# A change to a kernel

A Trainium2 kernel in raw Bass. Each change is traced through the code before it is run; then its result is given, and at the end why.

## The inputs

From the reference program:

~~~python
kernel_name = 'mk_flamingo_gated_d1_seqx_r2_970b48'
~~~

The reference program's inputs, by name, type and shape:

~~~text
x: float32 [2, 2048, 512]
ctx_1024: float32 [2, 77, 512]
mask_BxSxS2_ik0: int32 [2, 2048, 77]
g_xattn: float32 [1]
g_ffn: float32 [1]
L0_xattn_Wq: float32 [512, 512]
L0_xattn_bq: float32 [512]
L0_xattn_Wk: float32 [512, 512]
L0_xattn_bk: float32 [512]
L0_xattn_Wv: float32 [512, 512]
L0_xattn_bv: float32 [512]
L0_xattn_Wo: float32 [512, 512]
L0_xattn_bo: float32 [512]
L0_ffn_gate_w: float32 [8, 512]
L0_ffn_w1: float32 [8, 512, 2048]
L0_ffn_w2: float32 [8, 2048, 512]
~~~

## The kernel

This version passes the check below. Parts that the changes do not touch are left out, as marked.

~~~python
from contextlib import ExitStack
import numpy as np
import concourse.bass as bass
from concourse import mybir
F32 = mybir.dt.float32
F32R = mybir.dt.float32r
BF16 = mybir.dt.bfloat16
I32 = mybir.dt.int32
U32 = mybir.dt.uint32
ALU = mybir.AluOpType
ACT = mybir.ActivationFunctionType
AX = mybir.AxisListType
P = 128
BANK = 512
EPS = 1e-5
MASKED = -1.0e30
BITS = 30
BITS_PER_STEP = 3
CANDS = 2 ** BITS_PER_STEP - 1
STEPS = BITS // BITS_PER_STEP
def wait(eng, sem, value):
    if not isinstance(value, int) or value > 0:
        eng.wait_ge(sem, value)
class Tally:
    def __init__(self, sem):
        self.sem, self.n = sem, 0
    def mark(self, ins):
        ins.then_inc(self.sem, 1)
        self.n += 1
        return self.n
def flamingo_layer(nc, x, ctx_in, mask, g_xattn, g_ffn, Wq, bq, Wk, bk, Wv, bv, Wo, bo, gate_w, w1, w2, out):
    B, S, D = x.shape
    J = ctx_in.shape[1]
    E, _, F = w1.shape
    CAP = 2 * S // E
    KD = D // P
    KF = F // P
    TB = S // P
    NT = B * TB
    Q = 4
    NQ = NT // Q
    QB = NQ // B
    NC = CAP // P
    G = B * E
    BJ = B * J
    JE = J + E
    NV = 5
    SCALE = float(D) ** -0.5
# ... lines 49 to 52 left out
    xn_rows = [nc.dram_tensor(f"xn_rows{b}", [S, D], F32, kind="Internal").ap() for b in range(B)]
# ... lines 54 to 58 left out
    with whole:
        def sem(name):
            return whole.enter_context(nc.semaphore(name))
        def keep(name, shape, dt):
            return whole.enter_context(nc.sbuf_tensor(name, shape, dt))
        bank = [whole.enter_context(nc.psum_tensor(f"bank{i}", [P, BANK], F32)) for i in range(8)]
# ... lines 65 to 73 left out
        def choice(name, dt, shape=(P, TB, E)):
            return chooser.enter_context(nc.sbuf_tensor(name, list(shape), dt))
# ... lines 76 to 106 left out
        def first(name, shape, dt, stack=early):
            return stack.enter_context(nc.sbuf_tensor(name, shape, dt))
# ... lines 109 to 181 left out
        dve_own = sem("dve_own")
# ... lines 183 to 193 left out
        routed = sem("routed")
        added = sem("added")
        logit_out = sem("logit_out")
        x1_out = [sem(f"x1_out{i}") for i in range(2)]
        xn_out = [sem(f"xn_out{i}") for i in range(2)]
# ... lines 199 to 244 left out
        BC = 3 * KD
        needs_in = {"cols": (0, 5 * 16), "ctx": (1, 16), "turn_k": (2, 16), "qk": (3, 16), "turn_v": (4, 16),
                    "turn_o": (5, 16)}
        def wait_evacuated(eng, n):
            eng.wait_ge(prep_act, n // 2 + 1)
            if n >= 1:
                eng.wait_ge(prep_dve, (n + 1) // 2)
        def prep_pe(pe):
            pe.wait_ge(consts, 1)
            for n, (name, i, after) in enumerate(steps):
                bk = bank[n % 2]
                if name in needs_in:
                    which, value = needs_in[name]
# ... lines 258 to 312 left out
        def prep_out(eng, mine, is_act):
            def copy(dst, src, scale=None, bias=None):
                if is_act:
                    if bias is not None:
                        return eng.activation(dst, src, ACT.Identity, bias=bias)
                    return eng.activation(dst, src, ACT.Copy, scale=1.0 if scale is None else scale)
                if bias is not None:
                    return eng.tensor_scalar(dst, src, bias, None, ALU.add)
                if scale is not None:
                    return eng.tensor_scalar(dst, src, scale, None, ALU.mult)
                return eng.tensor_copy(dst, src)
            for n, (name, i, _) in enumerate(steps):
                if (n % 2 == 0) != is_act:
                    continue
                bk = bank[n % 2]
                eng.wait_ge(prep_full, n + 1)
                if name == "cols":
                    last = copy(cols[:, :], bk[:, 0:BC + KD * E])
                elif name == "ctx":
                    last = copy(ctxT[:, :, i, :], bk[:, 0:KD * J].rearrange("p (k j) -> p k j", k=KD))
                elif name == "turn_k":
                    last = copy(wkT[:, i, :], bk[:, :])
                elif name == "turn_v":
                    last = copy(wvT[:, i, :], bk[:, :])
                elif name == "turn_o":
                    last = copy(woT[:, i, :], bk[:, :])
                elif name in ("kT", "vT"):
                    eng.wait_ge(prep_act, 1)
                    for h in range(2):
                        c = 2 * i + h
                        at = c + (0 if name == "kT" else KD)
                        last = copy((kT if name == "kT" else vT)[:, c, :], bk[:, h * BJ:(h + 1) * BJ],
                                    bias=cols[:, at:at + 1])
                elif name == "cb":
                    last = copy(cb[:, :, :].rearrange("p b j -> p (b j)"), bk[:, 0:BJ], scale=SCALE)
                elif name == "qk":
                    for h in range(2):
                        last = copy(qkg[:, 2 * i + h, :, 0:J],
                                    bk[:, h * BJ:(h + 1) * BJ].rearrange("p (b j) -> p b j", b=B), scale=SCALE)
                    if not is_act:
                        eng.wait_ge(prep_act, 1)
                        for b in range(B):
                            last = copy(qkg[:, :, b, J:JE], cols[:, BC:BC + KD * E].rearrange("p (k e) -> p k e", k=KD))
                elif name == "mean":
                    eng.wait_ge(prep_act, 6)
                    eng.wait_ge(prep_dve, 6)
                    last = eng.tensor_tensor(qkc[:, :, :, :].rearrange("p k b j -> p k (b j)"),
                                             qkg[:, :, :, :].rearrange("p k b j -> p k (b j)"),
                                             bk[:, 0:B * JE].unsqueeze(1).to_broadcast([P, KD, B * JE]), ALU.subtract)
                elif name == "vo":
                    eng.wait_ge(gates_done, 1)
                    eng.wait_ge(consts, 3)
                    eng.tensor_tensor(vo[0:J, i, :], bk[0:J, :], bo_all[:, :], ALU.add).then_inc(vo_sum, 1)
                    eng.wait_ge(vo_sum, i + 1)
                    last = eng.tensor_scalar(vo[0:J, i, :], vo[0:J, i, :], gates[0:J, 0:1], None, ALU.mult)
                elif name == "voT":
                    last = copy(voT[:, :, i, :], bk[:, 0:KD * J].rearrange("p (k j) -> p k j", k=KD))
                elif name == "vg":
                    last = copy(vg[0:J, :, :], bk[0:J, 0:B * E].rearrange("p (b e) -> p b e", b=B))
                last.then_inc(mine, 1)
        turns = []
        for it in range(NQ + 1):
            turns += [("x", it, i) for i in range(Q) if it < NQ]
            turns += [("e", it - 1, 0)] if it >= 1 else []
            turns += [("s", it, 0)] if it < NQ else []
        turn_at = {t: n for n, t in enumerate(turns)}
        T_BANKS = (2, 3, 4)
        O_BANKS = (bank[0], bank[1])
        SC_BANK, VG_BANK, CHOICE_BANK = bank[5], bank[6], bank[7]
        CHOOSE_FROM, PLACES = QB + 1, 4
        def turn_bank(turn):
            return bank[T_BANKS[turn_at[turn] % 3]]
        def pe_bank_free(pe, turn):
            wait(pe, turn_out, turn_at[turn] - 2)
        def attention_pe(pe, between):
            for it in range(NQ + 1):
                q = it
                if q < NQ:
                    pe.wait_ge(x_in[q % 3], 16 * (q // 3 + 1))
                    for i in range(Q):
                        pe_bank_free(pe, ("x", q, i))
                        for k in range(KD):
                            last = pe.transpose(turn_bank(("x", q, i))[:, k * P:(k + 1) * P],
                                                x_s[:, q % 3, i, k * P:(k + 1) * P], ident[:, :])
                        last.then_inc(turned, 1)
                        if i == 1:
                            between(it - 1, 2)
                else:
                    between(it - 1, 2)
                q = it - 1
                if q >= 0:
                    pe.wait_ge(exped, q + 1)
                    pe_bank_free(pe, ("e", q, 0))
                    for i in range(Q):
                        last = pe.transpose(turn_bank(("e", q, 0))[0:J, i * P:(i + 1) * P], ex[:, q % 2, i, :],
                                            ident[:, :])
                    last.then_inc(turned, 1)
                between(it - 1, 3)
                q = it
                if q < NQ:
                    b = q // QB
                    if q == 0:
                        wait_evacuated(pe, 13)
                    pe_bank_free(pe, ("s", q, 0))
                    pe.wait_ge(turn_out, turn_at["x", q, Q - 1] + 1)
                    for k in range(KD):
                        last = pe.matmul(turn_bank(("s", q, 0))[0:JE, :], qkc[:, k, b, :], xT[:, q % 2, k, :],
                                         start=(k == 0), stop=(k == KD - 1))
                        if k == 1:
                            between(it, 0)
                    last.then_inc(turned, 1)
                else:
                    between(it, 0)
                between(it, 1)
                for i in range(Q):
                    q = it - 1
                    if q >= 0:
                        b = q // QB
                        if i == 0:
                            if q == 0:
                                wait_evacuated(pe, len(steps) - 1)
                            pe.wait_ge(turn_out, turn_at["e", q, 0] + 1)
                            wait(pe, logit_out, q)
                        n = Q * q + i
                        wait(pe, added, n - 1)
                        pe.matmul(O_BANKS[n % 2][:, :], eT[:, q % 2, i * P:(i + 1) * P], vo[:, b, :],
                                  start=True, stop=True).then_inc(weighed, 1)
                        last = pe.matmul(VG_BANK[:, i * E:(i + 1) * E], eT[:, q % 2, i * P:(i + 1) * P], vg[:, b, :],
                                         start=True, stop=True)
                        if i == Q - 1:
                            last.then_inc(routed, 1)
                    q = it
                    if i == 0 and q < NQ:
                        pe.wait_ge(turn_out, turn_at["s", q, 0] + 1)
                        wait(pe, sc_ready, q)
                        for t in range(Q):
                            last = pe.transpose(SC_BANK[:, t * JE:(t + 1) * JE], sT[:, q % 2, t * P:(t + 1) * P],
                                                ident[0:JE, 0:JE])
                        last.then_inc(scored, 1)
# ... lines 452 to 454 left out
            def sums(q):
                act.wait_ge(x_in[q % 3], 16 * (q // 3 + 1))
                wait(act, stats1, q)
                for i in range(Q):
                    last = act.activation(spare[:, i, :], x_s[:, q % 3, i, :], ACT.Copy,
                                          accum_out=xsum[:, q % 2, i:i + 1])
                last.then_inc(x_summed, 1)
                act.wait_ge(x_summed, q + 1)
                act.activation(xmean[:, q % 2, :], xsum[:, q % 2, :], ACT.Copy, scale=-1.0 / D).then_inc(mean_ready, 1)
            def squares(q):
                act.wait_ge(mean_ready, q + 1)
                wait(act, normed1, q - 1)
                for i in range(Q):
                    last = act.activation(spare[:, i, :], x_s[:, q % 3, i, :], ACT.Square,
                                          bias=xmean[:, q % 2, i:i + 1], accum_out=xvar[:, q % 2, i:i + 1])
                last.then_inc(stats1, 1)
# ... lines 471 to 483 left out
                    act.wait_ge(turned, turn_at["e", q, 0] + 1)
                    wait(act, routed, q - 1)
                    act.wait_ge(consts, 3)
                    act.activation(eT[0:J, q % 2, :], turn_bank(("e", q, 0))[0:J, :], ACT.Copy).then_inc(turn_out, 1)
                if it == NQ:
                    for f in range(2):
                        weight_high_act(act, 0, f)
                q = it
                if q < NQ:
                    squares(q)
                    act.wait_ge(turned, turn_at["s", q, 0] + 1)
                    wait(act, scored, q - 1)
                    act.activation(sT[:, q % 2, :], turn_bank(("s", q, 0))[0:JE, :], ACT.Copy).then_inc(turn_out, 1)
                    if q + 1 < NQ:
                        sums(q + 1)
                    act.wait_ge(smax_ready, q + 1)
                    if q >= 2:
                        act.wait_ge(turned, turn_at["e", q - 2, 0] + 1)
                        act.wait_ge(added, Q * (q - 1))
                    for i in range(Q):
                        last = act.activation(ex[:, q % 2, i, :], sc[:, q % 2, i, :], ACT.Exp,
                                              bias=smaxn[:, q % 2, i:i + 1], accum_out=rsum[:, q % 2, i:i + 1])
                    last.then_inc(exped, 1)
                if it == CHOOSE_FROM:
                    choice_act(act, 0)
        def attention_pool(pool):
            own = Tally(pool_own)
            def first_deviations(q):
                s = q % 2
                pool.wait_ge(stats1, q + 1)
                own.mark(pool.tensor_scalar(norm1[:, s, 0, :], xvar[:, s, :], 1.0 / D, EPS, ALU.mult, ALU.add))
                pool.wait_ge(pool_own, own.n)
                pool.tensor_tensor(norm1[:, s, 1, :], norm1[:, s, 0, :], powers[:, :], ALU.pow).then_inc(normed1, 1)
            def second_deviations(q):
                mv, nm, s = mv2, norm2, q % 2
                own.mark(pool.tensor_scalar(nm[:, s, 0, :], mv[:, s, :, 1], EPS, None, ALU.add))
                own.mark(pool.tensor_scalar(nm[:, s, 1, :], mv[:, s, :, 0], -1.0, None, ALU.mult))
                pool.wait_ge(pool_own, own.n)
                pool.tensor_tensor(nm[:, s, 2, :], nm[:, s, 0, :], powers[:, :], ALU.pow).then_inc(deviated2, 1)
                pool.wait_ge(deviated2, q + 1)
                own.mark(pool.tensor_tensor(nm[:, s, 3, :], nm[:, s, 1, :], nm[:, s, 2, :], ALU.mult))
                pool.wait_ge(pool_own, own.n)
            def mask_biases(q):
                if q == 0:
                    pool.wait_ge(mask_in, 16)
                    pool.wait_ge(prep_dve, 5)
                wait(pool, sc_ready, q - 1)
                wait(pool, mask_ready, q)
                own.mark(pool.tensor_scalar(mflag[:, :, :], mask_i[:, Q * q:Q * q + Q, :], 0.0, MASKED,
                                            ALU.is_equal, ALU.mult))
                pool.wait_ge(pool_own, own.n)
                pool.tensor_tensor(mbias[:, q % 2, :, :], mflag[:, :, :],
                                   cb[:, q // QB, :].unsqueeze(1).to_broadcast([P, Q, J]), ALU.add)\
                    .then_inc(mask_ready, 1)
            mask_biases(0)
            first_deviations(0)
            for it in range(NQ + 1):
                if it + 1 < NQ:
                    mask_biases(it + 1)
                if it == NQ:
                    for f in range(2):
                        weight_low_pool(pool, 0, f)
                if it == 0:
                    first_deviations(1)
                q = it - 1
                if q >= 0:
                    pool.wait_ge(stats2, q + 1)
                    if q >= 2:
                        pool.wait_ge(logit_out, q - 1)
                        pool.wait_ge(xn_out[q % 2], 16 * (q // 2))
                    second_deviations(q)
                    for i in range(Q):
                        if i == Q // 2 and it + 1 < NQ:
                            first_deviations(it + 1)
                        pool.tensor_scalar(xn2[:, q % 2, i, :], x1[:, q % 2, i, :], norm2[:, q % 2, 2, i:i + 1],
                                           norm2[:, q % 2, 3, i:i + 1], ALU.mult, ALU.add).then_inc(normed2, 1)
        def attention_dve(dve, own, between):
            def step(ins):
                own.mark(ins)
                dve.wait_ge(dve_own, own.n)
            def logits_out(q):
                s = q % 2
                dve.wait_ge(routed, q + 1)
                step(dve.tensor_tensor(lg1[:, 0, :, :], VG_BANK[:, 0:Q * E].rearrange("p (i e) -> p i e", i=Q),
                                       rinv[:, s, :].unsqueeze(2).to_broadcast([P, Q, E]), ALU.mult))
                step(dve.tensor_tensor(lg1[:, 1, :, :], lg1[:, 0, :, :], xg1[:, s, :, :], ALU.add))
                dve.wait_ge(deviated2, q + 1)
                dve.tensor_tensor(logits[:, q // QB, (q % QB) * Q:(q % QB) * Q + Q, :], lg1[:, 1, :, :],
                                  norm2[:, s, 2, :].unsqueeze(2).to_broadcast([P, Q, E]), ALU.mult)\
                   .then_inc(logit_out, 1)
            def weigh(q, i):
                n = Q * q + i
                if i == 0:
                    dve.wait_ge(exped, q + 1)
                    step(dve.reciprocal(rinv[:, q % 2, :], rsum[:, q % 2, :]))
                    if q >= 2:
                        dve.wait_ge(x1_out[q % 2], 16 * (q // 2))
                        dve.wait_ge(normed2, Q * (q - 1))
                dve.wait_ge(weighed, n + 1)
                dve.scalar_tensor_tensor(out=x1[:, q % 2, i, :], in0=O_BANKS[n % 2][:, :],
                                         scalar=rinv[:, q % 2, i:i + 1], in1=x_s[:, q % 3, i, :],
                                         op0=ALU.mult, op1=ALU.add).then_inc(added, 1)
            for it in range(NQ + 2):
                for place in (0, 1):
                    between(it, place)
                if it >= 2:
                    logits_out(it - 2)
                if 0 <= it - 1 < NQ:
                    weigh(it - 1, 0)
                q = it
                if q < NQ:
                    bk = SC_BANK[:, 0:Q * JE].rearrange("p (i j) -> p i j", i=Q)
                    dve.wait_ge(scored, q + 1)
                    dve.wait_ge(normed1, q + 1)
                    dve.wait_ge(mask_ready, q + 1)
                    if q >= 1:
                        dve.wait_ge(exped, q)
                    own.mark(dve.tensor_copy(xg1[:, q % 2, :, :], bk[:, :, J:JE]))
                    for i in range(Q):
                        last = dve.scalar_tensor_tensor(out=sc[:, q % 2, i, :], in0=bk[:, i, 0:J],
                                                        scalar=norm1[:, q % 2, 1, i:i + 1],
                                                        in1=mbias[:, q % 2, i, :], op0=ALU.mult, op1=ALU.add)
                        own.mark(last) if i < Q - 1 else last.then_inc(sc_ready, 1)
                    dve.wait_ge(sc_ready, q + 1)
                    dve.wait_ge(dve_own, own.n)
                    step(dve.tensor_reduce(smax[:, q % 2, :], sc[:, q % 2, :, :], AX.X, ALU.max))
                    dve.tensor_scalar(smaxn[:, q % 2, :], smax[:, q % 2, :], -1.0, None, ALU.mult)\
                       .then_inc(smax_ready, 1)
                q = it - 1
                if 0 <= q < NQ:
                    for i in range(1, Q):
                        weigh(q, i)
                between(it, 2)
                if 0 <= q < NQ:
                    if q >= 1:
                        dve.wait_ge(stats2, q)
                    for i in range(Q):
                        dve.wait_ge(added, Q * q + i + 1)
                        own.mark(dve.bn_stats(st2[:, i, :], x1[:, q % 2, i, :]))
                    dve.wait_ge(dve_own, own.n)
                    for i in range(Q):
                        last = dve.bn_aggr(mv2[:, q % 2, i, :], st2[:, i, :])
                        own.mark(last) if i < Q - 1 else last.then_inc(stats2, 1)
                between(it, 3)
        def attention_over(eng):
            eng.wait_ge(logit_out, NQ)
            for i in range(2):
                eng.wait_ge(x1_out[i], 16 * (NQ // 2))
                eng.wait_ge(xn_out[i], 16 * (NQ // 2))
        NE = TB * E
        N_PIECES = STEPS + 3
        def flat(t):
            return t[:, :, :].rearrange("p t e -> p (t e)")
        def over_tiles(t):
            return t.unsqueeze(1).to_broadcast([P, TB, E])
        def tile_counts(dve, dst, flags):
            with nc.allow_low_precision(reason="counts up to 16"):
                return dve.tensor_reduce(dst, flags, AX.X, ALU.add)
        def choice_act(act, b):
            act.wait_ge(pdiff, b + 1)
            act.activation(flat(pexp), flat(prob), ACT.Exp).then_inc(pexped, 1)
        def choice_dve(dve, own, b, piece):
            def step(ins):
                own.mark(ins)
                dve.wait_ge(dve_own, own.n)
            over_e = [pstat[:, i, :].unsqueeze(2).to_broadcast([P, TB, E]) for i in range(3)]
            if piece == 0:
                dve.wait_ge(logit_out, QB * (b + 1))
                lg = logits[:, b, :, :]
                step(dve.tensor_reduce(pstat[:, 0, :], lg, AX.X, ALU.max))
                dve.tensor_tensor(prob[:, :, :], lg, over_e[0], ALU.subtract).then_inc(pdiff, 1)
                own.mark(dve.memset(found[:, 0, CANDS, :], 0.0))
                dve.wait_ge(pexped, b + 1)
                step(dve.tensor_reduce(pstat[:, 1, :], pexp[:, :, :], AX.X, ALU.add))
                step(dve.reciprocal(pstat[:, 2, :], pstat[:, 1, :]))
                step(dve.tensor_tensor(prob[:, :, :], pexp[:, :, :], over_e[2], ALU.mult))
            if 1 <= piece <= STEPS:
                s = piece - 1
                dve.wait_ge(bit_total, b * STEPS + s + 1)
                step(dve.scalar_tensor_tensor(out=found[:, s % 2, 0:CANDS, :],
                                              in0=CHOICE_BANK[:, 0:CANDS * E].rearrange("p (c e) -> p c e", c=CANDS),
                                              scalar=float(CAP), in1=cand[:, :, :].bitcast(F32),
                                              op0=ALU.is_ge, op1=ALU.mult))
                step(dve.tensor_reduce(found[:, 1 - s % 2, CANDS, :], found[:, s % 2, :, :].rearrange("p c e -> p e c"),
                                       AX.X, ALU.max))
            thr = found[:, STEPS % 2, CANDS, :]
            if piece < STEPS:
                s = piece
                step(dve.tensor_tensor(cand[:, :, :], bit_table[:, s, :, :].to_broadcast([P, CANDS, E]),
                                       found[:, s % 2, CANDS, :].bitcast(I32).unsqueeze(1).to_broadcast([P, CANDS, E]),
                                       ALU.bitwise_or))
                reach = dve.tensor_tensor(atleast[:, :, :, :],
                                          prob[:, :, :].unsqueeze(1).to_broadcast([P, CANDS, TB, E]),
                                          cand[:, :, :].bitcast(F32).unsqueeze(2).to_broadcast([P, CANDS, TB, E]),
                                          ALU.is_ge)
                if b == 0:
# ... lines 680 to 694 left out
            elif piece == STEPS + 1:
                dve.wait_ge(pick_sum, 2 * b + 1)
                step(dve.tensor_scalar(need[:, :], CHOICE_BANK[:, NE:NE + E], -1.0, float(CAP), ALU.mult, ALU.add))
                step(dve.tensor_tensor(fits[:, :, :], CHOICE_BANK[:, 0:NE].rearrange("p (t e) -> p t e", t=TB),
                                       over_tiles(need[:, :]), ALU.is_lt))
                step(dve.tensor_tensor(fits[:, :, :], fits[:, :, :], tied[:, :, :], ALU.mult))
# ... lines 701 to 704 left out
            elif piece == STEPS + 2:
                dve.wait_ge(pick_sum, 2 * b + 2)
                step(dve.tensor_copy(flat(place_i), CHOICE_BANK[:, 0:NE]))
                step(dve.tensor_scalar(flat(part_i), flat(place_i), P - 1, None, ALU.bitwise_and))
                step(dve.tensor_copy(slot_lo[:, b, :, :], part_i[:, :, :]))
# ... lines 710 to 713 left out
        def running_place(pe, flags):
            d, f = CHOICE_BANK[:, 0:NE], flat(flags)
            for s in range(1, TB):
                pe.matmul(d[:, s * E:], ones_m[:, :], f[:, 0:(TB - s) * E], start=(s == 1), stop=False,
                          skip_group_check=True)
            return pe.matmul(d, below_m[:, :], f, start=False, stop=True, skip_group_check=True)
        def choice_pe(pe, b, piece):
            if piece < STEPS:
                if b == 0 and piece == 0:
                    pe.wait_ge(consts, CONSTS)
                pe.wait_ge(bit_count, b * STEPS + piece + 1)
                total = CHOICE_BANK[:, 0:CANDS * E]
                if b == 0:
                    for t in range(TB):
# ... lines 728 to 733 left out
            elif piece == STEPS:
                pe.wait_ge(pick_in, 2 * b + 1)
                running_place(pe, tied)
                pe.matmul(CHOICE_BANK[:, NE:NE + E], ones_m[:, :], count[:, 0, :], start=True, stop=True)\
                  .then_inc(pick_sum, 1)
            elif piece == STEPS + 1:
                pe.wait_ge(pick_in, 2 * b + 2)
                running_place(pe, chosen).then_inc(pick_sum, 1)
        def beside_attention(do):
            def between(it, place):
                at = (it - CHOOSE_FROM) * PLACES + place - 2
                if 0 <= at < N_PIECES:
                    do(0, at)
            return between
        H_BANKS = (bank[4], bank[5])
        Y_BANKS = (bank[0], bank[1], bank[2], bank[3])
        X_BANKS, SLOT_BANK = (bank[6], bank[7]), bank[7]
        LAG = 2
        AHEAD = 3
        def hidden_pe(pe, e, b, f, inside=None):
            n = e * 2 * KF + b * KF + f
            if f == 0:
                pe.wait_ge(x_split, (e * 2 + b + 1) * NC)
            if b == 0:
                pe.wait_ge(w1_low, e * KF + f + 1)
            wait(pe, h_act, n - 1)
            for k in range(KD):
                for part, xpart in ((W1_HIGH, xTh), (W1_HIGH, xTl), (W1_LOW, xTh)):
                    last = pe.matmul(H_BANKS[f % 2][:, :], weights[:, f, part, k * P:(k + 1) * P],
                                     xpart[:, b, k, :],
                                     start=(k == 0 and part == W1_HIGH and xpart is xTh),
                                     stop=(k == KD - 1 and part == W1_LOW))
                if k == 1 and inside is not None:
                    choice_pe(pe, 1, inside)
            last.then_inc(h_sum, 1)
# ... lines 769 to 784 left out
        def slots_pe(pe, g):
            pe.wait_ge(hot, g + 1)
            for t in range(TB):
                last = pe.matmul(SLOT_BANK[:, 0:NC * NV], onehot[:, t, :],
                                 carried[:, t, :, :].rearrange("p c v -> p (c v)"),
                                 start=(t == 0), stop=(t == TB - 1))
            last.then_inc(slots_sum, 1)
        def tokens_pe(pe, g, c):
            pe.wait_ge(gathered[c], (g + 1) * 16)
            wait(pe, x_split, g * NC + c - 1)
            for k in range(KD):
                last = pe.transpose(X_BANKS[c % 2][:, k * P:(k + 1) * P], xg[:, c, k * P:(k + 1) * P], ident[:, :])
            last.then_inc(x_turned, 1)
        def hot_dve(dve, g, e, b):
            wait(dve, slots_sum, g)
            lo = slot_lo[:, b, :, bass.ds(e, 1)] if not isinstance(e, int) else slot_lo[:, b, :, e:e + 1]
            hi = slot_hi[:, b, :, bass.ds(e, 1)] if not isinstance(e, int) else slot_hi[:, b, :, e:e + 1]
            va = values[:, b, :, bass.ds(e, 1), :] if not isinstance(e, int) else values[:, b, :, e:e + 1, :]
            dve.tensor_tensor(onehot[:, :, :], iota_slot[:, :].unsqueeze(1).to_broadcast([P, TB, P]),
                              lo.to_broadcast([P, TB, P]), ALU.is_equal)
            dve.tensor_tensor(blockhot[:, :, :], iota_block[:, :].unsqueeze(1).to_broadcast([P, TB, NC]),
                              hi.to_broadcast([P, TB, NC]), ALU.is_equal).then_inc(slots_own, 1)
            dve.wait_ge(slots_own, g * 4 + 1)
            dve.tensor_tensor(carried[:, :, :, :], blockhot[:, :, :].unsqueeze(3).to_broadcast([P, TB, NC, NV]),
                              va.to_broadcast([P, TB, NC, NV]), ALU.mult).then_inc(hot, 1)
        def slots_dve(dve, g, e, b):
            dve.wait_ge(slots_sum, g + 1)
            dve.tensor_copy(got[:, :, :], SLOT_BANK[:, 0:NC * NV].rearrange("p (c v) -> p c v", c=NC))\
               .then_inc(slots_own, 1)
            dve.wait_ge(slots_own, g * 4 + 2)
            dve.tensor_tensor(slot_gate[:, b, 0, :], got[:, :, 3], got[:, :, 4], ALU.add).then_inc(slots_own, 1)
            dve.wait_ge(slots_own, g * 4 + 3)
            dve.tensor_tensor(slot_gate[:, b, 1, :], got[:, :, 2], slot_gate[:, b, 0, :], ALU.add)\
               .then_inc(slots_own, 1)
            for c in range(NC):
                wait(dve, scattered[c], (g - 1) * 16)
            row = dve.scalar_tensor_tensor(out=slot_row[:, b, :], in0=got[:, :, 0], scalar=float(P),
                                           in1=got[:, :, 1], op0=ALU.mult, op1=ALU.add)
            if b == 0:
                row.then_inc(slots_ready, 1)
            else:
                row.then_inc(row_ready, 1)
                dve.wait_ge(row_ready, e + 1)
                dve.tensor_scalar(slot_source[:, :], slot_row[:, b, :], float(-b * S), None, ALU.add)\
                   .then_inc(slots_ready, 1)
        def split_tokens_dve(dve, g, b, c):
            dve.wait_ge(x_turned, g * NC + c + 1)
            src = X_BANKS[c % 2][:, :].rearrange("p (k t) -> p k t", k=KD)
            high, low = xTh[:, b, :, c * P:(c + 1) * P], xTl[:, b, :, c * P:(c + 1) * P]
            dve.tensor_copy(high, src).then_inc(x_high, 1)
            dve.wait_ge(x_high, g * NC + c + 1)
            dve.tensor_tensor(low, src, high.bitcast(F32), ALU.subtract).then_inc(x_split, 1)
        def split_hidden_dve(dve, e, b, f):
            n = e * 2 * KF + b * KF + f
            dve.wait_ge(h_act, n + 1)
            wait(dve, y_sum, n - 1)
            dve.tensor_copy(hh[:, f % 2, :], hf[:, f % 2, :]).then_inc(h_high, 1)
            dve.wait_ge(h_high, n + 1)
            dve.tensor_tensor(hl[:, f % 2, :], hf[:, f % 2, :], hh[:, f % 2, :].bitcast(F32), ALU.subtract)\
               .then_inc(h_split, 1)
        def gelu_act(act, e, b, f):
            n = e * 2 * KF + b * KF + f
            act.wait_ge(h_sum, n + 1)
            wait(act, h_split, n - 1)
            act.activation(hf[:, f % 2, :], H_BANKS[f % 2][:, :], ACT.Gelu).then_inc(h_act, 1)
        def output_rows(eng, e, b, c, done):
            g = e * 2 + b
            eng.wait_ge(y_sum, e * 2 * KF + (b + 1) * KF)
            wait(eng, scattered[c], g * 16)
            gate = slot_gate[:, b, 1, c:c + 1]
            if eng is nc.scalar:
                ins = eng.activation(y[:, c, :], Y_BANKS[c][:, :], ACT.Copy, scale=gate)
            else:
                ins = eng.tensor_scalar(y[:, c, :], Y_BANKS[c][:, :], gate, None, ALU.mult)
            ins.then_inc(done, 1)
        def weight_high_act(act, e, f):
            n = e * KF + f
            used = (e - 1) * 2 * KF + KF + f + 1
            wait(act, h_sum, used)
            wait(act, y_sum, used)
            act.wait_ge(w1_in[f % 2], e * (KF // 2) * 16 + (f // 2 + 1) * 16)
            act.activation(weights[:, f, W1_HIGH, :], raw1[:, f % 2, :, :].rearrange("p k f -> p (k f)"), ACT.Copy).then_inc(w1_high, 1)
            act.wait_ge(w2_in[f % 2], e * (KF // 2) * 16 + (f // 2 + 1) * 16)
            act.activation(weights[:, f, W2_HIGH, :], raw2[:, f % 2, :], ACT.Copy).then_inc(w2_high, 1)
        def weight_low_pool(pool, e, f):
            n = e * KF + f
            pool.wait_ge(w1_high, n + 1)
            pool.tensor_tensor(weights[:, f, W1_LOW, :], raw1[:, f % 2, :, :].rearrange("p k f -> p (k f)"),
                               weights[:, f, W1_HIGH, :].bitcast(F32), ALU.subtract)\
                .then_inc(w1_low, 1)
            pool.wait_ge(w2_high, n + 1)
            pool.tensor_tensor(weights[:, f, W2_LOW, :], raw2[:, f % 2, :], weights[:, f, W2_HIGH, :].bitcast(F32),
                               ALU.subtract)\
                .then_inc(w2_low, 1)
        def gather_pool(pool, g, b, c):
            pool.wait_ge(slots_ready, g + 1)
            wait(pool, x_turned, (g - 1) * NC + c + 1)
            if isinstance(g, int) and g == 0:
                for i in range(2):
                    pool.wait_ge(xn_out[i], 16 * (QB // 2))
            pool.sem_inc(gathers, 1)
            source = slot_row[:, 0, c:c + 1] if b == 0 else slot_source[:, c:c + 1]
            pool.indirect_dma_start(xg[:, c, :], None, xn_rows[b],
                                    bass.IndirectOffsetOnAxis(ap=source, axis=0))\
                .then_inc(gathered[c], 16)
        def scatter_pool(pool, e, b, c):
            g = e * 2 + b
            done, at = (y_act, c) if c < 2 else (y_dve, c - 2)
            pool.wait_ge(done, g * 2 + at + 1)
            for other in range(NC):
                wait(pool, scattered[other], g * 16)
            pool.sem_inc(scatters, 1)
            pool.indirect_dma_start(out_rows, bass.IndirectOffsetOnAxis(ap=slot_row[:, b, c:c + 1], axis=0),
                                    y[:, c, :], None, compute_op=ALU.add).then_inc(scattered[c], 16)
        USUAL = (1, 3, (4, 6, 8, 10), (6, 8, 10, 12))
        FIRST = (10, 11, (11, 11, 12, 12), (13, 14, 14, 15))
        def next_group(e, b):
            return (e, 1) if b == 0 else (e + 1, 0)
        def plan(e, b):
            return FIRST if isinstance(e, int) and e == 0 and b == 0 else USUAL
        def choice_pieces(e, b, f):
            if isinstance(e, int) and e == 0 and b == 0 and f >= 0:
                pairs = N_PIECES - 1 - FIRST[0]
                first = 1 + f + min(f, pairs)
                return [n for n in range(first, first + (2 if f < pairs else 1)) if n < N_PIECES]
            return []
        def new_weights(e, b, f, final):
            if isinstance(e, int) and e == 0 and b == 0:
                return [(0, f + AHEAD)] if f + AHEAD < KF else []
            if b == 0 and f < LAG and not (isinstance(e, int) and e == 0):
                return [(e, KF - LAG + f)]
            if b == 1 and f >= LAG and not final:
                return [(e + 1, f - LAG)]
            return []
        def expert_pe(pe, e, final):
            for b in range(B):
                end = final and b == B - 1
                ne, nb = next_group(e, b)
                g = e * 2 + b + 1
                hot_at, slots_at, gather_at, turn_at_f = plan(e, b)
                for f in range(KF):
                    late, soon = (choice_pieces(e, b, f - 1) + [None, None])[1], (choice_pieces(e, b, f) + [None])[0]
                    if f + 1 < KF:
                        hidden_pe(pe, e, b, f + 1, late)
                    if not end and f == slots_at:
                        slots_pe(pe, g)
                    for c in range(NC):
                        if not end and turn_at_f[c] == f:
                            tokens_pe(pe, g, c)
                    if f + 1 == KF and not end:
                        hidden_pe(pe, ne, nb, 0)
                    output_pe(pe, e, b, f, soon)
        def expert_dve(dve, own, e, final):
            for b in range(B):
                end = final and b == B - 1
                ne, nb = next_group(e, b)
                g = e * 2 + b + 1
                hot_at, slots_at, gather_at, turn_at_f = plan(e, b)
                for f in range(KF):
                    for piece in choice_pieces(e, b, f)[:1]:
                        choice_dve(dve, own, 1, piece)
                    if f + 1 < KF:
                        split_hidden_dve(dve, e, b, f + 1)
                    for piece in choice_pieces(e, b, f)[1:]:
                        choice_dve(dve, own, 1, piece)
                    if not end:
                        if f == hot_at:
                            hot_dve(dve, g, ne, nb)
                        if f == slots_at:
                            slots_dve(dve, g, ne, nb)
                        for c in range(NC):
                            if turn_at_f[c] == f:
                                split_tokens_dve(dve, g, nb, c)
                    if f + 1 == KF and not end:
                        split_hidden_dve(dve, ne, nb, 0)
                for c in (2, 3):
                    output_rows(dve, e, b, c, y_dve)
        def expert_act(act, e, final):
# ... lines 963 to 974 left out
        def expert_pool(pool, e, final):
            for b in range(B):
# ... lines 977 to 980 left out
                for f in range(KF):
                    for chunk in new_weights(e, b, f, final):
                        weight_low_pool(pool, *chunk)
                    for c in range(NC):
                        if not end and gather_at[c] == f:
                            gather_pool(pool, g, nb, c)
                for c in range(NC):
                    scatter_pool(pool, e, b, c)
        def load_weights(sp, e, f):
            n = e * KF + f
            wait(sp, w1_low, n - 1)
            sp.dma_start(raw1[:, f % 2, :, :], w1_v[e, :, :, f * P:(f + 1) * P] if isinstance(e, int) else
                         w1_v[bass.ds(e, 1), :, :, f * P:(f + 1) * P].rearrange("o p k f -> (o p) k f"))\
              .then_inc(w1_in[f % 2], 16)
            wait(sp, w2_low, n - 1)
            sp.dma_start(raw2[:, f % 2, :], w2_v[e, :, f, :] if isinstance(e, int) else
                         w2_v[bass.ds(e, 1), :, f, :].rearrange("o p d -> (o p) d"))\
              .then_inc(w2_in[f % 2], 16)
        CONSTS = 5 + CANDS
        @block.sync
        def _(sp):
            small = [(bias_rows[0:KD, :], bk.rearrange("(c p) -> c p", p=P)),
                     (bias_rows[KD:2 * KD, :], bv.rearrange("(c p) -> c p", p=P)),
                     (bias_rows[2 * KD:3 * KD, :], bq.rearrange("(c p) -> c p", p=P)),
                     (bo_all[:, :], bo.rearrange("(a d) -> a d", a=1).to_broadcast([J, D])),
                     (gate_raw[:, :], gate_w)]
            sp.dma_start(raw_k[:, :, :], Wk.rearrange("(c p) e -> p c e", p=P)).then_inc(lin[2], 16)
            for dst, src in small:
                sp.dma_start(dst, src).then_inc(lin[0], 16)
            sp.dma_start(ctx_raw[:, :, :], ctx_in.rearrange("b j d -> j b d")).then_inc(lin[1], 16)
            sp.dma_start(x_s[:, 0, :, :], x_q[0]).then_inc(x_in[0], 16)
            sp.dma_start(raw_q[:, :, :], Wq.rearrange("(c p) e -> p c e", p=P)).then_inc(lin[3], 16)
            sp.dma_start(raw_v[:, :, :], Wv.rearrange("(c p) e -> p c e", p=P)).then_inc(lin[4], 16)
            sp.dma_start(x_s[:, 1, :, :], x_q[1]).then_inc(x_in[1], 16)
            sp.dma_start(raw_o[:, :, :], Wo.rearrange("(c p) e -> p c e", p=P)).then_inc(lin[5], 16)
            sp.dma_start(mask_i[:, :, :], mask_v).then_inc(mask_in, 16)
            sp.dma_start(x_s[:, 2, :, :], x_q[2]).then_inc(x_in[2], 16)
            for q in range(NQ):
                sp.wait_ge(added, Q * q + Q)
                sp.dma_start(out_q[q], x1[:, q % 2, :, :]).then_inc(x1_out[q % 2], 16)
                if q + 3 < NQ:
                    sp.dma_start(x_s[:, q % 3, :, :], x_q[q + 3]).then_inc(x_in[q % 3], 16)
                elif q + 3 < NQ + 2:
                    load_weights(sp, 0, q + 3 - NQ)
                sp.wait_ge(normed2, Q * q + Q)
                sp.dma_start(xn_q[q // QB][q % QB], xn2[:, q % 2, :, :]).then_inc(xn_out[q % 2], 16)
            for f in range(2, KF):
                load_weights(sp, 0, f)
            with sp.Fori(1, E) as e:
                for f in range(KF):
                    load_weights(sp, e, f)
            for c in range(NC):
                sp.wait_ge(scattered[c], 16 * G)
        @block.gpsimd
        def _(pool):
            pool.dma_start(gates_raw[:, 0:1], g_xattn.rearrange("(a o) -> a o", o=1).to_broadcast([P, 1]))\
                .then_inc(lin[6], 16)
            pool.dma_start(gates_raw[:, 1:2], g_ffn.rearrange("(a o) -> a o", o=1).to_broadcast([P, 1]))\
                .then_inc(lin[6], 16)
            pool.memset(ident[:, :], 0.0).then_inc(pool_start, 1)
            pool.memset(powers[:, :], -0.5).then_inc(pool_start, 1)
            pool.memset(vo[:, :, :], 0.0).then_inc(pool_start, 1)
            pool.memset(vg[:, :, :], 0.0).then_inc(pool_start, 1)
            pool.wait_ge(pool_start, 1)
            pool.affine_select(out=ident[:, :], in_=ident[:, :], compare_op=ALU.not_equal, fill=1.0, base=0,
                               pattern=[[-1, P]], channel_multiplier=1).then_inc(consts, 1)
            pool.memset(mean_m[:, :], 1.0 / D).then_inc(consts, 1)
            pool.wait_ge(pool_start, 4)
            pool.memset(eT[:, :, :], 0.0).then_inc(consts, 1)
            pool.memset(ones_m[:, :], 1.0).then_inc(consts, 1)
            pool.memset(below_m[:, :], 1.0).then_inc(pool_start, 1)
            for c in range(CANDS):
                pool.memset(bit_table[:, 0, c, :], (c + 1) << (BITS - BITS_PER_STEP)).then_inc(consts, 1)
            pool.wait_ge(pool_start, 5)
            pool.affine_select(out=below_m[:, :], in_=below_m[:, :], compare_op=ALU.is_gt, fill=0.0, base=0,
                               pattern=[[1, P]], channel_multiplier=-1).then_inc(consts, 1)
            pool.iota(vrow_i[:, :], pattern=[[1, NT]], base=0, channel_multiplier=0).then_inc(iotas, 1)
            pool.iota(vpar_i[:, :], pattern=[[1, 1]], base=0, channel_multiplier=1).then_inc(iotas, 1)
            pool.iota(iota_i[:, :], pattern=[[1, P]], base=0, channel_multiplier=0).then_inc(iotas, 1)
            attention_pool(pool)
            for c in range(NC):
                gather_pool(pool, 0, 0, c)
            attention_over(pool)
            for f in range(2, AHEAD):
                weight_low_pool(pool, 0, f)
            expert_pool(pool, 0, False)
            with pool.Fori(1, E - 1) as e:
                expert_pool(pool, e, False)
            expert_pool(pool, E - 1, True)
        @block.scalar
        def _(act):
            act.wait_ge(lin[6], 32)
            act.activation(gates[:, :], gates_raw[:, :], ACT.Tanh).then_inc(gates_done, 1)
            prep_out(act, prep_act, True)
            attention_act(act)
            choice_act(act, 1)
            act.activation(spare_gate[:, :], gates[:, 0:1], ACT.Gelu)
            attention_over(act)
            for f in range(2, AHEAD):
                weight_high_act(act, 0, f)
            gelu_act(act, 0, 0, 0)
            expert_act(act, 0, False)
            with act.Fori(1, E - 1) as e:
                expert_act(act, e, False)
            expert_act(act, E - 1, True)
        @block.vector
        def _(dve):
            own = Tally(dve_own)
            prep_out(dve, prep_dve, False)
            dve.wait_ge(iotas, 3)
            for b in range(B):
                own.mark(dve.tensor_copy(values[:, b, :, :, 0],
                                         vrow_i[:, b * TB:(b + 1) * TB].unsqueeze(2).to_broadcast([P, TB, E])))
                own.mark(dve.tensor_copy(values[:, b, :, :, 1],
                                         vpar_i[:, 0:1].unsqueeze(2).to_broadcast([P, TB, E])))
            own.mark(dve.tensor_copy(iota_slot[:, :], iota_i[:, :]))
            own.mark(dve.tensor_scalar(iota_block[:, :], iota_i[:, 0:NC], 1.0, None, ALU.add))
            dve.wait_ge(consts, CONSTS)
            for s in range(1, STEPS):
                own.mark(dve.tensor_scalar(bit_table[:, s, :, :], bit_table[:, 0, :, :], BITS_PER_STEP * s, None,
                                           ALU.logical_shift_right))
            attention_dve(dve, own, beside_attention(lambda b, n: choice_dve(dve, own, b, n)))
            hot_dve(dve, 0, 0, 0)
            slots_dve(dve, 0, 0, 0)
            choice_dve(dve, own, 1, 0)
            for c in range(NC):
                split_tokens_dve(dve, 0, 0, c)
            attention_over(dve)
            split_hidden_dve(dve, 0, 0, 0)
            expert_dve(dve, own, 0, False)
            with dve.Fori(1, E - 1) as e:
                expert_dve(dve, None, e, False)
            expert_dve(dve, None, E - 1, True)
        @block.tensor
        def _(pe):
            prep_pe(pe)
            attention_pe(pe, beside_attention(lambda b, n: choice_pe(pe, b, n)))
            slots_pe(pe, 0)
            for c in range(NC):
                tokens_pe(pe, 0, c)
            hidden_pe(pe, 0, 0, 0, 0)
            expert_pe(pe, 0, False)
            with pe.Fori(1, E - 1) as e:
                expert_pe(pe, e, False)
            expert_pe(pe, E - 1, True)
INPUTS = ["x", "ctx_1024", "mask_BxSxS2_ik0", "g_xattn", "g_ffn", "L0_xattn_Wq", "L0_xattn_bq", "L0_xattn_Wk",
          "L0_xattn_bk", "L0_xattn_Wv", "L0_xattn_bv", "L0_xattn_Wo", "L0_xattn_bo", "L0_ffn_gate_w", "L0_ffn_w1",
          "L0_ffn_w2"]
def kernel(**inputs):
    import concourse.bacc as bacc
    from concourse.bass_utils import run_bass_kernel_spmd
    nc = bacc.Bacc("TRN2", target_bir_lowering=False, num_devices=1)
    arrays, args = {}, []
    for name in INPUTS:
        a = np.ascontiguousarray(inputs[name])
        arrays[f"in_{name}"] = a
        args.append(nc.dram_tensor(f"in_{name}", a.shape, mybir.dt.from_np(a.dtype), kind="ExternalInput").ap())
    shape = inputs["x"].shape
    args.append(nc.dram_tensor("layer_out", shape, F32, kind="ExternalOutput").ap())
    flamingo_layer(nc, *args)
    r = run_bass_kernel_spmd(nc, [arrays], core_ids=[0])
    return r.results[0]["layer_out"]
~~~

## The check

Each version is built for the chip and then run in the instruction-level simulator with its race detector on. The run must end, and the outputs must be finite and agree with the reference within bounds. A version can fail by a data race, a semaphore race, a deadlock, NaN or inf, wrong values, a read of memory that it has not written, or a refusal by the build. The simulator fills memory that was never written with NaN and refuses most reads of bytes that still belong to an earlier tile.

## Change 1, to the kernel above

~~~diff
--- before.py
+++ after.py
@@ -378,7 +378,7 @@
         turn_at = {t: n for n, t in enumerate(turns)}
         T_BANKS = (2, 3, 4)
         O_BANKS = (bank[0], bank[1])
-        SC_BANK, VG_BANK, CHOICE_BANK = bank[5], bank[6], bank[7]
+        VG_BANK, SC_BANK, CHOICE_BANK = bank[5], bank[6], bank[7]
         CHOOSE_FROM, PLACES = QB + 1, 4
         def turn_bank(turn):
             return bank[T_BANKS[turn_at[turn] % 3]]
@@ -543,6 +543,8 @@
                 if it == NQ:
                     for f in range(2):
                         weight_low_pool(pool, 0, f)
+                    for c in range(NC):
+                        gather_pool(pool, 0, 0, c)
                 if it == 0:
                     first_deviations(1)
                 q = it - 1
@@ -614,6 +616,9 @@
                     for i in range(1, Q):
                         weigh(q, i)
                 between(it, 2)
+                if it == NQ:
+                    hot_dve(dve, 0, 0, 0)
+                    slots_dve(dve, 0, 0, 0)
                 if 0 <= q < NQ:
                     if q >= 1:
                         dve.wait_ge(stats2, q)
@@ -1058,8 +1063,6 @@
             pool.iota(vpar_i[:, :], pattern=[[1, 1]], base=0, channel_multiplier=1).then_inc(iotas, 1)
             pool.iota(iota_i[:, :], pattern=[[1, P]], base=0, channel_multiplier=0).then_inc(iotas, 1)
             attention_pool(pool)
-            for c in range(NC):
-                gather_pool(pool, 0, 0, c)
             attention_over(pool)
             for f in range(2, AHEAD):
                 weight_low_pool(pool, 0, f)
@@ -1100,8 +1103,6 @@
                 own.mark(dve.tensor_scalar(bit_table[:, s, :, :], bit_table[:, 0, :, :], BITS_PER_STEP * s, None,
                                            ALU.logical_shift_right))
             attention_dve(dve, own, beside_attention(lambda b, n: choice_dve(dve, own, b, n)))
-            hot_dve(dve, 0, 0, 0)
-            slots_dve(dve, 0, 0, 0)
             choice_dve(dve, own, 1, 0)
             for c in range(NC):
                 split_tokens_dve(dve, 0, 0, c)
@@ -1118,6 +1119,7 @@
             slots_pe(pe, 0)
             for c in range(NC):
                 tokens_pe(pe, 0, c)
+            pe.wait_ge(logit_out, NQ)
             hidden_pe(pe, 0, 0, 0, 0)
             expert_pe(pe, 0, False)
             with pe.Fori(1, E - 1) as e:
~~~

### Trace

1. Hunks in order.
   - H1 swaps the banks: `VG_BANK` becomes bank[5], `SC_BANK` bank[6]; `CHOICE_BANK` stays bank[7].
   - H2 puts the four `gather_pool(pool, 0, 0, c)` calls into `attention_pool` at `it == NQ`, after `weight_low_pool` (`slots_ready`, `xn_out`, `gathered`, xg).
   - H3 puts `hot_dve`/`slots_dve` for group 0 after `between(it, 2)` at `it == NQ` (onehot, blockhot, carried, got, slot_row, bank[7]).
   - H4 and H5 remove the old calls.
   - H6 adds `pe.wait_ge(logit_out, NQ)` before the first `hidden_pe`.

2. Sizes. `y_act` for c < 2 and `y_dve` for c in (2, 3) give NC = 4 and CAP = 512. "counts up to 16" fits TB = 16, hence S = 2048, E = 8, B = 2, NT = 32, NQ = 8, QB = 4, CHOOSE_FROM = 5. N_PIECES = 13.

3. Is group 0's choice finished when the moved `hot_dve` reads slot_lo? `at = (it - 5) * 4 + place - 2`: it=5 gives pieces 0, 1; it=6 gives 2..5; it=7 gives 6..9; it=8 gives 10, 11, 12 at places 0, 1, 2. Piece 12 runs in `between(8, 2)`, directly ahead of H3. slot_lo is written under `step`, which waits `dve_own`. Lines 710-713, the tail of piece 12, are left out, so whether their last write is waited cannot be read. In the old order `logits_out(7)` put own-waits before `hot_dve`; that cover is now gone for any unwaited write there. For b=1, `choice_pieces` ends piece 12 at f=9 and hot runs at f=10 with no `dve_own` wait between, only the h_high waits. No printed line shows a fault.

4. Does PE reach `slots_pe(pe, 0)` without needing DVE beyond H3? At it=8 PE runs pieces 8, 9, 10, 11, then weighs q=7: `wait(pe, logit_out, q)` needs 7, given by `logits_out(6)` at the head of DVE it=8. n=31 needs `added` 30. DVE `weigh(7, 3)` needs `weighed` 32, all issued before `slots_pe`. Then `hot` 1 releases PE, and `slots_sum` 1 releases `slots_dve`. No cycle.

5. Does the pool block? At it=8 it waits `w1_high`, which ACT raises at its own `it == NQ` from raw1 loaded by SP at q=5 and q=6. Those loads need `added` 28 and normed2 from earlier groups only. Then it waits `slots_ready` 1, given by step 4. DVE before H3 needs from the pool `deviated2` 7 and `normed2` 24, both done by pool it=7. Afterwards `second_deviations(7)` waits `stats2` 8, which DVE raises after H3. `logits_out(7)` needs `deviated2` 8, which follows. This closes.

6. Can the gather's `pool.wait_ge(xn_out[i], 16 * (QB // 2))`, 32, be met by mixed stores? The old position had already seen 48 on both. Now xn_out[0] has seen 48 (q=6), while xn_out[1] has seen 32 through q=5. The q=5 store needs normed2 24, and the pool waited xn_out[1] ≥ 32 before writing that xn2. Store 3 had therefore landed before store 5 was issued. The Trainium skill's DMA page warns of exactly such shared semaphores; that wait avoids it. xn_rows0 is complete; later stores go to xn_rows1.

7. PSUM. `tokens_pe` writes X_BANKS bank[6] and bank[7], now possibly before `logits_out(7)` reads VG. VG is in bank[5], so they do not meet; under the old placement they would. SC's last read in bank[6] is DVE it=7, before `slots_ready`, which gates `gathered`. Bank[7]: `slots_dve` copies got before `slots_ready`; piece 12 read it before `hot`. Bank[5] is next written by `hidden_pe` f=1, behind H6's `logit_out` 8, and behind `x_split` 4, which DVE raises after all of `attention_dve`. Bank[4] gets f=0 behind the same waits. During attention VG and SC remain in separate whole banks with unchanged semaphores.

8. SBUF aliasing: allocations are left out. Does xg or onehot share bytes with x1 or xn2, still live at the new place? The old calls ran ahead of `attention_over`, with the last stores of both possibly in flight, so sharing would already have raced. x_s, ex, eT are finished: weigh(7, 3) precedes H3, and the VG matmuls precede `slots_sum`.

9. Removed blocks: group 0's `split_tokens_dve` still waits `x_turned`; `slots_own` counts 1..4 stay in one DVE order. Tokens c=2 needs `x_split` 1, reached after DVE it=9, and nothing before that waits on tokens.

10. No fault is established. The riskiest access is the token transpose into bank[6] while DVE finishes it=8 and 9; H1 together with `pe.wait_ge(logit_out, NQ)` closes it. The remaining doubt is the unseen tail of piece 12. The forecast is a pass.

Verdict before the run: it passes the check (chance of passing: 80 in 100).

### Result

The version passed the check.

## Why change 1 passed

A near version failed with a data race:

~~~text
PsumBankConflict: PSUM bank conflict (core 0): PE WRITE(bank6) and the earlier DVE READ(bank6) both use PSUM bank 6, partitions 0-31, and nothing orders them: the earlier instruction is DVE instruction #288 and engine PE is only synchronized with DVE instructions through #279.
Prior Instruction I-2858 : DVE TensorTensor wait:S[routed]>=8 out=[dt.float32@lg1_set:[[64, 128], [1, 32]]] in=[dt.float32@bank6_set:[[512, 128], [1, 32]], dt.float32@rinv_set+4:[[8, 128], [1, 4], [0, 8]]] op=AluOpType.mult  update:S[dve_own]++1
[cut]
~~~

From that version to this one:

~~~diff
--- before.py
+++ after.py
@@ -379,5 +379,5 @@
         T_BANKS = (2, 3, 4)
         O_BANKS = (bank[0], bank[1])
-        SC_BANK, VG_BANK, CHOICE_BANK = bank[5], bank[6], bank[7]
+        VG_BANK, SC_BANK, CHOICE_BANK = bank[5], bank[6], bank[7]
         CHOOSE_FROM, PLACES = QB + 1, 4
         def turn_bank(turn):
@@ -903,5 +903,5 @@
                                     y[:, c, :], None, compute_op=ALU.add).then_inc(scattered[c], 16)
         USUAL = (1, 3, (4, 6, 8, 10), (6, 8, 10, 12))
-        FIRST = (11, 11, (12, 12, 12, 12), (13, 14, 14, 15))
+        FIRST = (10, 11, (11, 11, 12, 12), (13, 14, 14, 15))
         def next_group(e, b):
             return (e, 1) if b == 0 else (e + 1, 0)
@@ -1120,4 +1120,5 @@
             for c in range(NC):
                 tokens_pe(pe, 0, c)
+            pe.wait_ge(logit_out, NQ)
             hidden_pe(pe, 0, 0, 0, 0)
             expert_pe(pe, 0, False)
~~~

The tightest place is group 0's token transposes. With `hot_dve` and `slots_dve` moved to `it == NQ`, `slots_ready` rises before `logits_out(7)`. The pool can therefore gather, and `tokens_pe` can write `X_BANKS`, bank[6] and bank[7], while DVE still has to read `VG_BANK`.

`VG_BANK, SC_BANK, CHOICE_BANK = bank[5], bank[6], bank[7]` keeps these apart. Bank[6] now holds scores, last read by DVE at it=7 and waited through `sc_ready` and `dve_own` before `slots_ready`.

In the near version bank[6] was `VG_BANK`. Its message names the DVE multiply into `lg1` with `wait:S[routed]>=8`, which is `logits_out(7)`, against a PE write to bank6, likely a `tokens_pe` transpose. PE knew DVE only through #279; the read was #288. The original kernel ran `hot_dve` after all of `attention_dve`, so the same banks were safe.

`VG_BANK` in bank[5] is next written by `hidden_pe` f=1. PE has by then passed `pe.wait_ge(logit_out, NQ)`, and also `x_split` 4, raised after the read's own `dve_own` wait; on the printed lines `x_split` alone would order it (not run without the new wait).

The rule is the Trainium skill's PSUM page: two engines must not use one bank and quadrant at once. The message reports the ordering half.

On a chip. No chip run of this version is shown, and a pass in the simulator leaves that open.

The trace in hindsight. The forecast was right. Step 7 decided it: "under the old placement they would" meet is what the near version's message shows.

Step 10 is false in "H1 together with `pe.wait_ge(logit_out, NQ)` closes it": PE issues `tokens_pe` before that wait, so for bank[6] the bank swap alone closes it; the wait concerns bank[5].

Step 3 is false in "only the h_high waits": `split_hidden_dve` also waits `h_act` and `y_sum`, and `hot_dve` waits `slots_sum`.

Steps 3 and 8 rested on left-out lines, the tail of piece 12 and the allocations. Step 8 also omits `norm2`, `xg1`, `lg1` and `mv2`, still in use after the moved calls. Its "eT are finished" is false for the writes of `hot_dve`: DVE has by then waited `weighed` 32 only, and the last `VG_BANK` matmul, which also reads `eT`, is issued after the matmul that raises it; `slots_sum` comes after those writes. The pass settles both doubts for the checker.

To carry over. When work that releases a later phase is moved ahead of the last reads of an earlier phase, list every PSUM bank the later phase writes and find each bank's last reader. A wait placed after the new writes on the writing engine's queue does not protect those writes.
